# A change to a kernel

A Trainium2 kernel in raw Bass. Each change is traced through the code before it is run; then its result is given, and at the end why.

## The inputs

From the reference program:

~~~python
kernel_name = 'mk_cond_resid_d1_seqx_r2_6b83ad'
~~~

The reference program's inputs, by name, type and shape:

~~~text
x: float32 [16, 512, 512]
itok_BxS_0_999: int32 [16, 512]
itok_BxS_0_4: int32 [16, 512]
cond_512: float32 [16, 256]
cond_64: float32 [16, 64]
fside_Bx32_0: float32 [16, 32]
mask_BxS_ik0: int32 [16, 512]
L0_cond_pw_g: float32 [500, 512]
L0_cond_pw_b: float32 [500, 512]
L0_cond_cp_g: float32 [5, 512]
L0_cond_cp_b: float32 [5, 512]
L0_cond_tm_g: float32 [5, 512]
L0_cond_tm_b: float32 [5, 512]
L0_cond_ms_g: float32 [3, 512]
L0_cond_ms_b: float32 [3, 512]
L0_cond_mem_W1: float32 [256, 512]
L0_cond_mem_b1: float32 [512]
L0_cond_mem_W2: float32 [512, 512]
L0_cond_mem_b2: float32 [512]
L0_cond_mem_g: float32 [512]
L0_cond_mem_be: float32 [512]
L0_cond_noi_W1: float32 [64, 512]
L0_cond_noi_b1: float32 [512]
L0_cond_noi_W2: float32 [512, 512]
L0_cond_noi_b2: float32 [512]
L0_cond_noi_g: float32 [512]
L0_cond_noi_be: float32 [512]
L0_cond_res_W1: float32 [32, 512]
L0_cond_res_b1: float32 [512]
L0_cond_res_W2: float32 [512, 512]
L0_cond_res_b2: float32 [512]
L0_cond_res_g: float32 [512]
L0_cond_res_be: float32 [512]
L0_cond_int_W1: float32 [3072, 512]
L0_cond_int_b1: float32 [512]
L0_cond_int_W2: float32 [512, 512]
L0_cond_int_b2: float32 [512]
L0_cond_int_g: float32 [512]
L0_cond_int_be: float32 [512]
L0_cond_aw: float32 [6]
~~~

## The kernel

This version passes the check below. Parts that the changes do not touch are left out, as marked.

~~~python
from contextlib import ExitStack
import numpy as np
import concourse.bass as bass
from concourse import mybir
from concourse.alu_op_type import AluOpType as ALU
BATCHES, TOKENS, D = 16, 512, 512
P = 128
TT = TOKENS // P
FT = D // P
KT = 4 * FT
PAIRS = KT // 2
SLOTS = 4
STAGE = 6
EPS = 1e-5
NETS = 3
NB = NETS * BATCHES
ORDER = [("x", f) for f in range(FT)]
for _f in range(FT):
    ORDER += [("t", _f), ("s", _f)]
ORDER += [("h", f) for f in range(FT)]
# ... lines 21 to 27 stand in the diff
    x_v = x.rearrange("b (p t) d -> b p t d", t=TT)
    out_v = out.rearrange("b (p t) d -> b p t d", t=TT)
    stats_dram = nc.dram_tensor("token_stats", (2, P, 2 * TT), f32, kind="Internal").ap()
    with ExitStack() as ctx:
        def sb(name, shape, dt=f32):
            return ctx.enter_context(nc.sbuf_tensor(name, shape, dt))
        def sem(name):
            return ctx.enter_context(nc.semaphore(name))
# ... lines 36 to 40 left out
        r_sb = sb("r_sb", [P, TT, D])
# ... lines 42 to 44 left out
        cat_lo = sb("cat_lo", [P, SLOTS, 2, TOKENS], f32r)
        with ExitStack() as prologue:
# ... lines 47 to 55 stand in the diff
            z_sb = before.enter_context(nc.sbuf_tensor("z_sb", [P, FT, TOKENS], f32))
        hid_lo = sb("hid_lo", [P, FT, TOKENS], f32r)
        w1_hi = sb("w1_hi", [P, KT, D], f32r)
        w1_lo = sb("w1_lo", [P, KT, D], f32r)
        w2_hi = sb("w2_hi", [P, FT, D], f32r)
        w2_lo = sb("w2_lo", [P, FT, D], f32r)
        class_tab = sb("class_tab", [P, 2, D], f32r)
        class_bias = sb("class_bias", [P, D], f32r)
        onehot = sb("onehot", [P, TOKENS], f32r)
# ... lines 65 to 71 stand in the diff
        batch_bias = sb("batch_bias", [P, FT, BATCHES])
        row_ids = sb("row_ids", [P, BATCHES * 2 * TT], i32)
# ... lines 74 to 76 left out
        minus_half = sb("minus_half", [P, TT])
        eps_col = sb("eps_col", [P, TT])
# ... lines 79 to 88 left out
        yrs = sb("yrs", [P, TT])
        fst = sb("fst", [P, TT, 6])
# ... lines 91 to 99 stand in the diff
            return v.rearrange("p (a b) -> p a b", b=dims[0]) if dims else v
# ... lines 101 to 117 stand in the diff
        dve_used = sem("dve_used")
        act_used = sem("act_used")
        half_ready = sem("half_ready")
        cols_cleared = sem("cols_cleared")
# ... lines 122 to 126 left out
        sum_lo_done = sem("sum_lo_done")
        tab_hi_done = sem("tab_hi_done")
        tables_ready = sem("tables_ready")
        cols_ready = sem("cols_ready")
# ... lines 131 to 144 stand in the diff
        ids_in = sem("ids_in")
        stats_out = sem("stats_out")
# ... lines 147 to 191 left out
        biased = sem("biased")
        hid_done = sem("hid_done")
        second_done = sem("second_done")
        def wait(eng, s, value):
            if not isinstance(value, int) or value > 0:
                eng.wait_ge(s, value)
        tiles = []
        def add(tensor, row, rows=P):
# ... lines 200 to 216 stand in the diff
            return order.index(n) + 1
        def stage_wait(eng, n):
            eng.wait_ge(stage_in[n % STAGE], 16 * (n // STAGE + 1))
        def released(eng, n):
            if n in PE_TILES:
                eng.wait_ge(pe_used, count(PE_TILES, n))
            if n in ACT_TILES:
                eng.wait_ge(act_used, count(ACT_TILES, n))
            if n in DVE_TILES:
                eng.wait_ge(dve_used, count(DVE_TILES, n))
# ... lines 227 to 230 left out
        def _(sp):
            def load_x(b):
                wait(sp, ymul, TT * b)
                sp.dma_start(x_sb[:, :, :], x_v[b]).then_inc(x_in, 16)
# ... lines 235 to 241 left out
            def spread_stats(b):
# ... lines 243 to 246 left out
                wait(sp, centred, b)
                wait(sp, scaled_ready, b)
# ... lines 249 to 252 left out
            def store(b, t):
                sp.wait_ge(added[t], 16 * (b + 1))
                sp.dma_start(out_v[b][:, t, :], r_sb[:, t, :]).then_inc(stored[t], 16)
            def stage_load(n):
                src, rows_in_tile = tiles[n]
                if n >= STAGE:
                    released(sp, n - STAGE)
# ... lines 260 to 282 stand in the diff
                    load_ids(b + 1)
                    load_xT(b + 1)
                if not first:
# ... lines 286 to 301 left out
        def _(pool):
# ... lines 303 to 307 left out
            def x_rstd(b):
# ... lines 309 to 324 left out
            def spread_first():
# ... lines 326 to 353 left out
            def gather_class(b, t):
                pool.wait_ge(ymul, TT * b + t + 1)
                pool.nop(nofuse=True)
                pool.indirect_dma_start(pw_rows[:, t, 0:D], None, cp[:, :],
                                        bass.IndirectOffsetOnAxis(ap=class_now[:, t:t + 1], axis=0)
                                        ).then_inc(class_rows_in[t], 16)
            def y_rstd(b, t):
                rstd(yaggr, TT * b + t + 1, yve, yve_done, yrs, yrs_done, ymv, slice(t, t + 1), TT * b + t + 1)
            def out_rstd(b, t):
                rstd(faggr, TT * b + t + 1, fve, fve_done, frs, frs_done, fmv, slice(t, t + 1), TT * b + t + 1)
            def add_x(b, t):
                pool.wait_ge(out_ready, TT * b + t + 1)
                pool.nop(nofuse=True)
                pool.dma_start(r_sb[:, t, :], x_v[b][:, t, :], accum_op=ALU.add).then_inc(added[t], 16)
            def sum_low(k):
                pool.wait_ge(sum_hi_done, k + 1)
# ... lines 370 to 405 stand in the diff
                    gather(b + 1, 0)
                    gather(b + 1, 1)
                if not first:
# ... lines 409 to 415 left out
                    class_ids(b + 1)
                if not first:
# ... lines 418 to 425 stand in the diff
                    add_x(b - 1, 1)
# ... lines 427 to 446 left out
        def _(act):
            def sum_first(k):
                n = SUM[k][0]
                stage_wait(act, n)
                wait(act, sum_lo_done, k - 1)
                act.activation(w_sum[k % 2], stage[n % STAGE], ACT.Copy, scale=w_mix[:, 2:3]).then_inc(act_used, 1)
            def sum_high(k):
                act.wait_ge(dve_used, count(DVE_TILES, SUM[k][2]))
                act.activation(w1_hi[:, k, :], w_sum[k % 2], ACT.Copy).then_inc(sum_hi_done, 1)
            def w_high(i):
                n, j = MOD[i - FT], SOURCE[ORDER[i][0]]
                stage_wait(act, n)
                act.activation(w1_hi[:, i, :], stage[n % STAGE], ACT.Copy, scale=w_mix[:, j:j + 1]).then_inc(act_used, 1)
            def w2_high(k):
                stage_wait(act, W2[k])
# ... lines 462 to 471 stand in the diff
                wait(act, used, 6 * (b - 1) + 5 + i)
                act.activation(cat_hi[:, slot(i), :, :], xc[:, 2 * i:2 * i + 2, :], ACT.Copy).then_inc(x_hi_done, 1)
            def ts_high(b, j):
                act.wait_ge(v_done, FT * b + j + 1)
                act.activation(cat_hi[:, slot(TS0 + j), :, :], v_ring[:, slot(TS0 + j), :, :], ACT.Copy).then_inc(ts_hi_done, 1)
            def h_high(b, i):
                act.wait_ge(filled, 6 * b + FT + i + 1)
                act.wait_ge(used, 6 * b + 3 + i)
                act.activation(cat_hi[:, slot(H0 + i), :, :], made_ps[:, :, :], ACT.Copy).then_inc(h_hi_done, 1)
            def y_hat(b, t):
                act.wait_ge(yscaled, TT * b + t + 1)
                act.wait_ge(yrs_done, TT * b + t + 1)
                act.activation(y_sb[:, t, :], y_sb[:, t, :], ACT.Copy, scale=yrs[:, t:t + 1]).then_inc(yhat_done, 1)
            def hidden(b, h):
                act.wait_ge(hid_done, FT * b + h + 1)
                wait(act, second_done, TT * b)
                act.activation(z_sb[:, h, :], hid_ps[:, h, :], ACT.Silu,
                               bias=batch_bias[:, h, bass.ds(b, 1)]).then_inc(z_done, 1)
            def hidden_high(b, i):
                act.wait_ge(z_done, FT * b + 2 * i + 2)
                act.activation(hid_hi[:, 2 * i:2 * i + 2, :], z_sb[:, 2 * i:2 * i + 2, :], ACT.Copy).then_inc(hid_hi_done, 1)
# ... lines 493 to 530 stand in the diff
                x_high(1, 1)
# ... lines 532 to 563 left out
        def _(dve):
            def link(ins):
                links[0] += 1
                ins.then_inc(dve_chain, 1)
                dve.wait_ge(dve_chain, links[0])
            def x_stats(b, t):
                if t == 0:
                    dve.wait_ge(x_in, 16 * (b + 1))
                dve.bn_stats(xst[:, t, :], x_sb[:, t, :]).then_inc(xstat, 1)
                dve.wait_ge(xstat, TT * b + t + 1)
                dve.nop(nofuse=True)
                dve.bn_aggr(xmv[:, t, :], xst[:, t, :]).then_inc(xaggr, 1)
            def x_low(b, i):
                dve.wait_ge(x_hi_done, 2 * b + i + 1)
                dve.tensor_tensor(cat_lo[:, slot(i), :, :], xc[:, 2 * i:2 * i + 2, :],
                                  cat_hi[:, slot(i), :, :].bitcast(f32), ALU.subtract).then_inc(x_lo_done, 1)
# ... lines 580 to 585 left out
            def centre(b):
                dve.wait_ge(x_lo_done, 2 * (b + 1))
                stats_here(b)
                mean = stats_bc[:, :, 0, :].rearrange("q p t -> q t p").unsqueeze(1).to_broadcast([P, FT, TT, P])
                v = xc[:, :, :].rearrange("q f (t p) -> q f t p", t=TT)
                dve.tensor_tensor(v, v, mean, ALU.subtract).then_inc(centred, 1)
# ... lines 592 to 598 stand in the diff
                stats_here(b)
                wait(dve, filled, 6 * (b - 1) + FT)
                dve.scalar_tensor_tensor(scaled[:, :].rearrange("q (t p) -> q t p", t=TT),
                                         ids_sb[:, :].rearrange("q (t p) -> q t p", t=TT), cls_val[:, 0:1],
                                         stats_bc[:, :, 1, :].rearrange("q p t -> q t p"),
                                         ALU.is_equal, ALU.mult).then_inc(scaled_ready, 1)
            def ts_mult(b, j):
# ... lines 606 to 608 left out
                if j < 2:
                    wait(dve, hid_done, FT * b)
# ... lines 611 to 614 left out
            def ts_low(b, j):
                dve.wait_ge(ts_hi_done, FT * b + j + 1)
                dve.tensor_tensor(cat_lo[:, slot(TS0 + j), :, :], v_ring[:, slot(TS0 + j), :, :],
                                  cat_hi[:, slot(TS0 + j), :, :].bitcast(f32), ALU.subtract).then_inc(ts_lo_done, 1)
            def h_low(b, i):
                dve.wait_ge(h_hi_done, 2 * b + i + 1)
                dve.tensor_tensor(cat_lo[:, slot(H0 + i), :, :], made_ps[:, :, :],
                                  cat_hi[:, slot(H0 + i), :, :].bitcast(f32), ALU.subtract).then_inc(h_lo_done, 1)
            def y_mul(b, t):
                dve.wait_ge(rows_in[t], 16 * (b + 1))
                dve.wait_ge(xrs_done, b + 1)
                wait(dve, filled, 6 * b)
                dve.scalar_tensor_tensor(y_sb[:, t, :], x_sb[:, t, :], xmv[:, t, 0:1], pw_rows[:, t, 0:D],
                                         ALU.subtract, ALU.mult).then_inc(ymul, 1)
            def y_add(b, t):
# ... lines 630 to 638 left out
            def y_norm(b, t):
                n = TT * b + t + 1
                dve.wait_ge(yaggr, n)
                dve.wait_ge(class_rows_in[t], 16 * (b + 1))
                dve.scalar_tensor_tensor(y_sb[:, t, :], y_sb[:, t, :], ymv[:, t, 0:1], pw_rows[:, t, 0:D],
                                         ALU.subtract, ALU.mult).then_inc(yscaled, 1)
# ... lines 645 to 668 left out
            def sum_blocks(k):
                dve.wait_ge(act_used, k + 1)
                for j in (1, 2):
                    n = SUM[k][j]
                    stage_wait(dve, n)
                    dve.scalar_tensor_tensor(w_sum[k % 2], stage[n % STAGE], w_mix[:, 2 + j:3 + j], w_sum[k % 2],
                                             ALU.mult, ALU.add).then_inc(dve_used, 1)
                    dve.wait_ge(dve_used, 2 * k + j)
            def w_low(i):
                n, j = MOD[i - FT], SOURCE[ORDER[i][0]]
                dve.wait_ge(act_used, count(ACT_TILES, n))
                dve.scalar_tensor_tensor(w1_lo[:, i, :], stage[n % STAGE], w_mix[:, j:j + 1],
                                         w1_hi[:, i, :].bitcast(f32), ALU.mult, ALU.subtract).then_inc(dve_used, 1)
# ... lines 682 to 686 left out
            def class_columns():
# ... lines 688 to 692 left out
                for cols, at, shift in groups:
                    for base in (HI, AGAIN):
                        dve.tensor_copy(cols[:, :, base + at:base + at + 5], shift).then_inc(cols_ready, 1)
                dve.wait_ge(cols_ready, 6)
                for cols, at, shift in groups:
                    dve.tensor_tensor(cols[:, :, LO + at:LO + at + 5], shift,
                                      cols[:, :, HI + at:HI + at + 5].bitcast(f32),
                                      ALU.subtract).then_inc(cols_ready, 1)
            def class_rows():
                dve.wait_ge(class_summed, 1)
                link(dve.tensor_copy(class_bias[:, :], o_ps[:, 1, :]))
# ... lines 704 to 733 stand in the diff
            links = [0]
            dve.wait_ge(small_in, 16)
            link(dve.reduce_max(w_tmp[:, 1:2], w_mix, AX.X))
            dve.tensor_scalar(w_tmp[:, 0:1], w_tmp[:, 1:2], -1.0, None, ALU.mult).then_inc(mix_max, 1)
            dve.wait_ge(mix_exp, 1)
            link(dve.reduce_sum(w_tmp[:, 2:3], w_mix, AX.X))
            link(dve.reciprocal(w_tmp[:, 3:4], w_tmp[:, 2:3]))
# ... lines 741 to 809 stand in the diff
                y_norm(1, 0)
                y_norm(1, 1)
# ... lines 812 to 870 left out
        def _(pe):
            def nets_hidden(n):
# ... lines 873 to 875 left out
                for h in range(FT):
                    i = n * FT + h
                    for c in parts:
                        depth = tiles[NET[c]][1]
                        ins = pe.matmul(o_ps[:, 0, i * BATCHES:(i + 1) * BATCHES],
                                        stage[NET[c] % STAGE][0:depth, h * P:(h + 1) * P], sT[0:depth, c, :],
                                        start=(c == parts[0]), stop=(c == parts[-1]))
                ins.then_inc(pe_used, len(parts))
            def class_sum(i):
                if i == 0:
                    pe.wait_ge(cols_ready, 9)
                pe.wait_ge(dve_used, count(DVE_TILES, MOD[i]))
                pe.matmul(o_ps[:, 1, :], class_cols[:, i, :], w1_hi[:, FT + i, :], start=(i == 0), stop=False)
                ins = pe.matmul(o_ps[:, 1, :], class_cols[:, i, :], w1_lo[:, FT + i, :], start=False, stop=(i == MODS - 1))
                if i == MODS - 1:
                    ins.then_inc(class_summed, 1)
# ... lines 892 to 920 stand in the diff
                    pe.wait_ge(scaled_ready, b + 1)
                    if isinstance(b, int) and b == 0:
                        pe.wait_ge(tables_ready, 1)
                else:
                    pe.wait_ge(v_done, FT * b + j)
                for i in range(2):
                    ins = pe.matmul(made_ps[:, i, :], class_tab[:, i, j * P:(j + 1) * P], scaled[:, :],
                                    start=True, stop=True)
                ins.then_inc(filled, 1)
            def fill_h(b, i):
# ... lines 931 to 935 left out
                for half in range(2):
                    f = 2 * i + half
                    for t in range(TT):
                        ins = pe.transpose(made_ps[:, half, t * P:(t + 1) * P], y_sb[:, t, f * P:(f + 1) * P], ident)
                ins.then_inc(filled, 1)
            def first_part(k, h, start=False):
                hi, lo = cat_hi[:, slot(k // 2), k % 2, :], cat_lo[:, slot(k // 2), k % 2, :]
                cols = slice(h * P, (h + 1) * P)
                acc = hid_ps[:, h, :]
                pe.matmul(acc, w1_hi[:, k, cols], hi, start=start, stop=False)
                pe.matmul(acc, w1_hi[:, k, cols], lo, start=False, stop=False)
                return pe.matmul(acc, w1_lo[:, k, cols], hi, start=False, stop=(k == KT - 1))
            def bias(h, start):
                return pe.matmul(hid_ps[:, h, :], class_bias[:, h * P:(h + 1) * P], onehot[:, :], start=start, stop=False)
            def pair_ready(b, n):
                if n < TS0:
                    pe.wait_ge(x_lo_done, 2 * b + n + 1)
                elif n < H0:
                    pe.wait_ge(ts_lo_done, FT * b + n - TS0 + 1)
            def pair(b, n):
                pair_ready(b, n)
                for k in (2 * n, 2 * n + 1):
                    if isinstance(b, int) and b == 0:
                        pe.wait_ge(dve_used, count(DVE_TILES, MOD[k - FT]))
                    for h in range(FT):
                        ins = first_part(k, h)
                ins.then_inc(used, 1)
            def first_pair(b):
                pair_ready(b, 0)
                pe.wait_ge(onehot_ready, b + 1)
                for h in range(FT):
                    pe.wait_ge(z_done, FT * (b - 1) + h + 1)
                    bias(h, start=True)
                    first_part(0, h)
                    ins = first_part(1, h)
# ... lines 971 to 976 stand in the diff
                        ins = first_part(k, h, start=(k == 0))
                    if k % 2:
                        ins.then_inc(used, 1)
            def half_pair(b, n, half):
                if half == 0:
                    pair_ready(b, n)
                for h in range(FT):
                    ins = first_part(2 * n + half, h)
                if half:
                    ins.then_inc(used, 1)
            def last_pairs(b, h):
                if h == 0:
                    pe.wait_ge(h_lo_done, 2 * b + 1)
                first_part(KT - 4, h)
                first_part(KT - 3, h)
# ... lines 992 to 1001 stand in the diff
                for k in range(FT):
                    pe.matmul(acc, hid_hi[:, k, cols], w2_hi[:, k, :], start=(k == 0), stop=False)
                    pe.matmul(acc, hid_lo[:, k, cols], w2_hi[:, k, :], start=False, stop=False)
# ... lines 1005 to 1045 stand in the diff
                fill(b, 2)
                pair(b, 2)
                second(b - 1, 1)
                fill(b, 3)
# ... lines 1050 to 1067 left out
_NETS = ["mem", "noi", "res"]
def kernel(**inputs):
# ... lines 1070 to 1073 left out
    def put(name, a):
        a = np.ascontiguousarray(a)
        arrays[name] = a
        return nc.dram_tensor(name, a.shape, mybir.dt.from_np(a.dtype), kind="ExternalInput").ap()
    def given(name):
        return np.asarray(inputs[name])
    def cond(name):
        return given("L0_cond_" + name)
    def by_column(ids):
        return ids.reshape(BATCHES, P, TT).transpose(0, 2, 1).reshape(BATCHES, 1, TOKENS)
    def cols(v):
        return v.reshape(FT, P).T
    def turned(tab):
        t = tab.T.reshape(FT, P, -1).transpose(1, 0, 2)
        return np.pad(t, ((0, 0), (0, 0), (0, 5 - t.shape[2]))).reshape(P, -1)
    def features_first(v):
# ... lines 1090 to 1102 stand in the diff
        class_of=class_of,
        b1T=np.concatenate([cols(cond(n + "_b1")) for n in _NETS], axis=1),
# ... lines 1105 to 1116 stand in the diff
    args = dict(
        x=put("x", xs),
        xT=put("xT", xs.reshape(BATCHES, P, TT, FT, P).transpose(0, 4, 3, 2, 1).reshape(BATCHES, P, FT * TOKENS)),
        ids=put("ids", np.where((np.arange(P) % 32 < SCL)[:, None], by_column(cls), by_column(scl))),
        pid=put("pid", np.stack([pathway.reshape(BATCHES, P, TT), cls.reshape(BATCHES, P, TT)], axis=2)
# ... lines 1122 to 1130 stand in the diff
        int_W1=put("int_W1", cond("int_W1")), int_W2=put("int_W2", cond("int_W2")),
        out=nc.dram_tensor("out", (BATCHES, TOKENS, D), mybir.dt.float32, kind="ExternalOutput").ap(),
    )
    build(nc, **args)
    r = run_bass_kernel_spmd(nc, [arrays], core_ids=[0])
    return r.results[0]["out"]
~~~

## The check

Each version is built for the chip and then run in the instruction-level simulator with its race detector on. The run must end, and the outputs must be finite and agree with the reference within bounds. A version can fail by a data race, a semaphore race, a deadlock, NaN or inf, wrong values, a read of memory that it has not written, or a refusal by the build. The simulator fills memory that was never written with NaN and refuses most reads of bytes that still belong to an earlier tile.

## Change 1, to the kernel above

~~~diff
--- before.py
+++ after.py
@@ -21,7 +21,7 @@
 MODS = KT - FT
 TS0, H0 = 2, 6
 HI, LO, AGAIN, SCL = 0, 32, 64, 16
-def build(nc, x, xT, ids, pid, small, small_at, scales, rows, net_vecs, pw, cp, W1s, W2s, int_W1, int_W2, out):
+def build(nc, x, xT, ids, pid, small, small_at, tm_g, ms_g, rows, pw, cp, W1s, W2s, int_W1, int_W2, out):
     f32, f32r, i32 = mybir.dt.float32, mybir.dt.float32r, mybir.dt.int32
     ACT = mybir.ActivationFunctionType
     AX = mybir.AxisListType
@@ -47,9 +47,14 @@
             def scratch(name, shape, dt=f32):
                 return prologue.enter_context(nc.sbuf_tensor(name, shape, dt))
             class_cols = scratch("class_cols", [P, MODS, P], f32r)
-            net_h = scratch("net_h", [NB, D])
             stage_more = scratch("stage_more", [P, 2, D])
-            net_hidT = scratch("net_hidT", [P, NETS * FT, NB])
+            net_hidT = scratch("net_hidT", [P, NETS * FT, BATCHES])
+            net_v = scratch("net_v", [P, FT, NB])
+            net_sq = scratch("net_sq", [P, FT, NB])
+            net_ve = scratch("net_ve", [P, NB])
+            net_rs = scratch("net_rs", [P, NB])
+            net_half = scratch("net_half", [P, NB])
+            mean_of = scratch("mean_of", [P, P])
             mT = scratch("mT", [P, FT, NB])
         hid_hi = sb("hid_hi", [P, FT, TOKENS], f32r)
         with ExitStack() as before:
@@ -65,7 +70,6 @@
         scaled = sb("scaled", [P, TOKENS], f32r)
         ids_sb = sb("ids_sb", [P, TOKENS], i32)
         o_sb = sb("o_sb", [P, 2, D])
-        net_be = sb("net_be", [NB, D])
         rows_bc = sb("rows_bc", [P, 3, D])
         b2_bc, g_bc, be_bc = [rows_bc[:, i, :] for i in range(3)]
         small_sb = sb("small_sb", [P, small.shape[1]])
@@ -91,9 +95,8 @@
         fmv = sb("fmv", [P, TT, 2])
         fve = sb("fve", [P, TT])
         frs = sb("frs", [P, TT])
-        nst = sb("nst", [P, 6])
-        nmv = sb("nmv", [P, 2])
-        nrs = sb("nrs", [P, 2])
+        net_gw = sb("net_gw", [P, FT, NETS])
+        net_bew = sb("net_bew", [P, FT, NETS])
         def part(name, *dims):
             at, n = small_at[name]
             v = small_sb[:, at:at + n]
@@ -101,17 +104,16 @@
         w_mix, ident, cls_val = part("aw"), part("identity"), part("class_of")
         b1_cols, ib1_cols = part("b1T"), part("ib1T")
         sT, shifts = part("sT", BATCHES), part("shifts", 5)
-        stage = [r_sb[:, i, :] for i in range(TT)] + [stage_more[:, 0, :], stage_more[:, 1, :]]
+        net_b2, net_g, net_be = part("net_b2", NETS), part("net_g", NETS), part("net_be", NETS)
+        stage = [r_sb[:, 0, :], r_sb[:, 1, :], stage_more[:, 0, :], stage_more[:, 1, :], r_sb[:, 2, :], r_sb[:, 3, :]]
         w_sum = [y_sb[:, 0, :], y_sb[:, 1, :]]
         tab_raw = y_sb[:, 2:4, :]
-        net_rows = [o_sb[0:NB, 0, :], o_sb[0:NB, 1, :], net_be[:, :]]
         hid_ps = ctx.enter_context(nc.psum_tensor("hid_ps", [P, FT, D], f32))
         made_ps = ctx.enter_context(nc.psum_tensor("made_ps", [P, 2, TOKENS], f32))
         o_ps = ctx.enter_context(nc.psum_tensor("o_ps", [P, 2, D], f32))
         small_in = sem("small_in")
         rows_bc_in = sem("rows_bc_in")
         row_ids_in = sem("row_ids_in")
-        net_rows_in = sem("net_rows_in")
         table_in = sem("table_in")
         stage_in = [sem(f"stage_in{i}") for i in range(STAGE)]
         pe_used = sem("pe_used")
@@ -131,14 +133,16 @@
         class_summed = sem("class_summed")
         class_bias_ready = sem("class_bias_ready")
         net_silu = sem("net_silu")
-        net_stats = sem("net_stats")
-        net_ve = sem("net_ve")
-        net_rs = sem("net_rs")
-        m_rows = sem("m_rows")
-        net_turned = sem("net_turned")
+        tab_cleared = sem("tab_cleared")
+        net_v_done = sem("net_v_done")
+        net_meaned = sem("net_meaned")
+        net_centred = sem("net_centred")
+        net_squared = sem("net_squared")
+        net_var_done = sem("net_var_done")
+        net_ve_done = sem("net_ve_done")
+        net_rs_done = sem("net_rs_done")
+        batch_summed = sem("batch_summed")
         mT_ready = sem("mT_ready")
-        batch_rows = sem("batch_rows")
-        batch_turned = sem("batch_turned")
         batch_bias_ready = sem("batch_bias_ready")
         x_in = sem("x_in")
         xT_in = sem("xT_in")
@@ -200,17 +204,12 @@
             tiles.append((tensor[row:row + rows, :], rows))
             return len(tiles) - 1
         SOURCE = {"h": 0, "t": 1, "s": 5}
+        NET = [add(W1s[0], c * P) for c in range(2)] + [add(W1s[n], 0, W1s[n].shape[0]) for n in (1, 2)]
+        NETW2 = [add(W2s[n], k * P) for n in range(NETS) for k in range(FT)]
         SUM = [[add(int_W1, j * D + k * P) for j in (2, 3, 4)] for k in range(FT)]
-        MOD, NET = [], []
-        for i, (kind, f) in enumerate(ORDER[FT:]):
-            if i == 6:
-                NET += [add(W1s[0], c * P) for c in range(2)]
-                NET += [add(W1s[n], 0, W1s[n].shape[0]) for n in (1, 2)]
-            MOD.append(add(int_W1, SOURCE[kind] * D + f * P))
-        NETW2 = [add(W2s[n], k * P) for n in range(NETS) for k in range(FT)]
+        MOD = [add(int_W1, SOURCE[kind] * D + f * P) for kind, f in ORDER[FT:]]
         W2 = [add(int_W2, k * P) for k in range(FT)]
-        BIAS = [add(int_W1, j * D + k * P) for k in range(FT) for j in (2, 3, 4)]
-        PE_TILES = NET + NETW2 + BIAS
+        PE_TILES = NET + NETW2 + [n for s in SUM for n in s]
         ACT_TILES = [s[0] for s in SUM] + MOD + W2
         DVE_TILES = [n for s in SUM for n in s[1:]] + MOD + W2
         def count(order, n):
@@ -260,23 +259,23 @@
                 sp.dma_start(stage[n % STAGE][0:rows_in_tile, :], src).then_inc(stage_in[n % STAGE], 16)
             sp.dma_start(small_sb[:, :], small).then_inc(small_in, 16)
             for n in range(len(tiles)):
-                if n == 3:
+                if n == NETW2[0]:
+                    sp.wait_ge(tab_cleared, 1)
+                    for base in (HI, LO, AGAIN):
+                        sp.dma_start(tab_raw[base:base + 5, 0, :], tm_g).then_inc(table_in, 16)
+                        sp.dma_start(tab_raw[base + SCL:base + SCL + 3, 1, :], ms_g).then_inc(table_in, 16)
+                if n == NETW2[9]:
+                    load_x(0)
+                if n == SUM[0][0]:
                     load_xT(0)
-                if n == 6:
-                    load_x(0)
-                if n == 9:
                     load_ids(0)
-                    sp.dma_start(tab_raw, scales).then_inc(table_in, 16)
                     sp.dma_start(row_ids[:, :], pid).then_inc(row_ids_in, 16)
-                if n == NETW2[0]:
-                    for i in range(3):
-                        sp.dma_start(net_rows[i], net_vecs[:, i, :]).then_inc(net_rows_in, 16)
-                    sp.dma_start(rows_bc[:, :, :], rows.partition_broadcast(P)).then_inc(rows_bc_in, 16)
                 if n == W2[0]:
                     load_x(1)
                     load_xT(1)
                     load_ids(1)
                 stage_load(n)
+            sp.dma_start(rows_bc[:, :, :], rows.partition_broadcast(P)).then_inc(rows_bc_in, 16)
             def chunk(b, first=False, last=False):
                 if not (first or last):
                     load_x(b + 1)
@@ -370,36 +369,35 @@
                 pool.tensor_tensor(w1_lo[:, k, :], w_sum[k % 2], w1_hi[:, k, :].bitcast(f32),
                                    ALU.subtract).then_inc(sum_lo_done, 1)
             def net_rstd():
-                pool.wait_ge(net_stats, 1)
-                pool.tensor_tensor(nrs[0:NB, 0:1], nmv[0:NB, 1:2], eps_col[0:NB, 0:1], ALU.add).then_inc(net_ve, 1)
-                pool.wait_ge(net_ve, 1)
-                pool.tensor_tensor(nrs[0:NB, 1:2], nrs[0:NB, 0:1], minus_half[0:NB, 0:1], ALU.pow).then_inc(net_rs, 1)
+                pool.wait_ge(net_ve_done, 1)
+                pool.tensor_tensor(net_rs[:, :], net_ve[:, :], net_half[:, :], ALU.pow).then_inc(net_rs_done, 1)
+            pool.memset(tab_raw, 0.0).then_inc(tab_cleared, 1)
             pool.memset(class_cols[:, :, :].bitcast(f32), 0.0).then_inc(cols_cleared, 1)
-            pool.memset(net_hidT[:, :, :], 0.0).then_inc(cols_cleared, 1)
+            pool.memset(mean_of[:, :], 1.0 / D).then_inc(cols_cleared, 1)
             pool.memset(minus_half[:, :], -0.5).then_inc(half_ready, 1)
+            pool.memset(net_half[:, :], -0.5).then_inc(half_ready, 1)
             pool.memset(eps_col[:, :], EPS).then_inc(half_ready, 1)
             pool.memset(split_by[:, :], 4097.0).then_inc(half_ready, 1)
-            pool.wait_ge(half_ready, 3)
-            sum_low(0)
-            sum_low(1)
+            pool.wait_ge(half_ready, 4)
+            pool.wait_ge(tab_hi_done, 1)
+            pool.tensor_tensor(class_tab[LO:LO + 32, :, :], tab_raw[LO:LO + 32, :, :],
+                               class_tab[LO:LO + 32, :, :].bitcast(f32), ALU.subtract).then_inc(tables_ready, 1)
+            pool.wait_ge(tables_ready, 1)
+            x_rstd(0)
+            spread_first()
+            net_rstd()
+            pool.wait_ge(net_rs_done, 1)
+            for k in range(FT):
+                sum_low(k)
             pool.wait_ge(row_ids_in, 16)
             path_ids(0)
             class_ids(0)
             for t in range(TT):
                 gather(0, t)
-            sum_low(2)
-            x_rstd(0)
-            spread_first()
-            sum_low(3)
-            pool.wait_ge(tab_hi_done, 1)
-            pool.wait_ge(sum_lo_done, FT)
-            pool.tensor_tensor(class_tab[LO:LO + 32, :, :], tab_raw[LO:LO + 32, :, :],
-                               class_tab[LO:LO + 32, :, :].bitcast(f32), ALU.subtract).then_inc(tables_ready, 1)
-            for half in range(2):
-                for t in (2 * half, 2 * half + 1):
-                    gather_class(0, t)
-                for t in (2 * half, 2 * half + 1):
-                    y_rstd(0, t)
+            for t in range(TT):
+                gather_class(0, t)
+            for t in range(TT):
+                y_rstd(0, t)
             def chunk(b, first=False, last=False):
                 if not last:
                     path_ids(b + 1)
@@ -418,8 +416,6 @@
                     out_rstd(b - 1, 0)
                     add_x(b - 1, 0)
                     out_rstd(b - 1, 1)
-                if first:
-                    net_rstd()
                 if not last:
                     x_rstd(b + 1)
                 if not first:
@@ -462,10 +458,8 @@
                 act.activation(w2_hi[:, k, :], stage[W2[k] % STAGE], ACT.Copy).then_inc(act_used, 1)
             def nets_silu():
                 act.wait_ge(pe_used, count(PE_TILES, NET[-1]))
-                act.wait_ge(cols_cleared, 2)
                 for i in range(NETS * FT):
-                    n = i // FT
-                    act.activation(net_hidT[:, i, n * BATCHES:(n + 1) * BATCHES], o_ps[:, 0, i * BATCHES:(i + 1) * BATCHES],
+                    act.activation(net_hidT[:, i, :], o_ps[:, 0, i * BATCHES:(i + 1) * BATCHES],
                                    ACT.Silu, bias=b1_cols[:, i:i + 1]).then_inc(net_silu, 1)
             def x_high(b, i):
                 act.wait_ge(xT_in, 16 * (b + 1))
@@ -493,38 +487,38 @@
             act.wait_ge(mix_max, 1)
             act.activation(w_mix, w_mix, ACT.Exp, bias=w_tmp[:, 0:1]).then_inc(mix_exp, 1)
             act.wait_ge(mix_ready, 1)
+            act.wait_ge(table_in, 16 * 6)
+            act.activation(class_tab[:, :, :], tab_raw, ACT.Copy).then_inc(tab_hi_done, 1)
+            nets_silu()
+            x_high(0, 0)
             sum_first(0)
+            x_high(0, 1)
             sum_first(1)
             sum_high(0)
-            x_high(0, 0)
             sum_first(2)
             sum_high(1)
-            act.wait_ge(table_in, 16)
-            act.activation(class_tab[:, :, :], tab_raw, ACT.Copy).then_inc(tab_hi_done, 1)
             sum_first(3)
             sum_high(2)
-            x_high(0, 1)
             sum_high(3)
-            w_high(4)
-            w_high(5)
             def first_chunk():
+                w_high(4)
+                w_high(5)
+                w_high(6)
                 ts_high(0, 0)
-                w_high(6)
                 w_high(7)
+                w_high(8)
                 ts_high(0, 1)
-                w_high(8)
                 w_high(9)
+                w_high(10)
                 ts_high(0, 2)
-                y_hat(0, 0)
-                y_hat(0, 1)
-                nets_silu()
-                w_high(10)
                 w_high(11)
+                w_high(12)
                 ts_high(0, 3)
-                for i in range(12, KT):
-                    w_high(i)
-                y_hat(0, 2)
-                y_hat(0, 3)
+                w_high(13)
+                w_high(14)
+                for t in range(TT):
+                    y_hat(0, t)
+                w_high(15)
                 h_high(0, 0)
                 x_high(1, 0)
                 h_high(0, 1)
@@ -592,7 +586,8 @@
             def onehots(b):
                 dve.wait_ge(ids_in, 16 * (b + 1))
                 if isinstance(b, int) and b == 1:
-                    dve.wait_ge(biased, 1)
+                    dve.wait_ge(biased, FT - 1)
+                    dve.wait_ge(hid_done, 1)
                 else:
                     wait(dve, used, 6 * (b - 1) + 1)
                 dve.tensor_scalar(onehot[:, :], ids_sb[:, :], cls_val[:, 0:1], None, ALU.is_equal).then_inc(onehot_ready, 1)
@@ -704,30 +699,35 @@
                 dve.tensor_tensor(class_bias[AGAIN:AGAIN + 32, :], o_ps[AGAIN:AGAIN + 32, 1, :],
                                   class_bias[AGAIN:AGAIN + 32, :].bitcast(f32),
                                   ALU.subtract).then_inc(class_bias_ready, 1)
-            def nets_stats():
+            def net_cols(v):
+                return v.unsqueeze(3).to_broadcast([P, FT, NETS, BATCHES])
+            def by_net(v):
+                return v.rearrange("p f (n b) -> p f n b", b=BATCHES)
+            def nets_weights():
+                mix = w_mix[:, 2:2 + NETS].unsqueeze(1).to_broadcast([P, FT, NETS])
+                link(dve.tensor_tensor(net_gw[:, :, :], net_g, mix, ALU.mult))
+                link(dve.tensor_tensor(net_bew[:, :, :], net_be, mix, ALU.mult))
+            def nets_centre():
                 dve.wait_ge(pe_used, count(PE_TILES, NETW2[-1]))
-                dve.wait_ge(net_rows_in, 16 * 3)
-                link(dve.tensor_tensor(net_h[:, :], o_ps[0:NB, 0, :], net_rows[0], ALU.add))
-                link(dve.bn_stats(nst[0:NB, :], net_h[:, :]))
-                dve.bn_aggr(nmv[0:NB, :], nst[0:NB, :]).then_inc(net_stats, 1)
-            def nets_norm():
-                dve.wait_ge(net_rs, 1)
-                link(dve.tensor_scalar(net_h[:, :], net_h[:, :], nmv[0:NB, 0:1], nrs[0:NB, 1:2],
-                                       ALU.subtract, ALU.mult))
-                link(dve.tensor_tensor(net_h[:, :], net_h[:, :], net_rows[1], ALU.mult))
-                dve.tensor_tensor(net_h[:, :], net_h[:, :], net_rows[2], ALU.add).then_inc(m_rows, 1)
-            def nets_weigh():
-                dve.wait_ge(net_turned, 1)
-                turned = o_ps[:, 0, 0:FT * NB].rearrange("p (k q) -> p k q", q=NB)
-                for n in range(NETS):
-                    cols = slice(BATCHES * n, BATCHES * (n + 1))
-                    dve.tensor_scalar(mT[:, :, cols], turned[:, :, cols], w_mix[:, 2 + n:3 + n], None,
-                                      ALU.mult).then_inc(mT_ready, 1)
-            def batch_copy():
-                dve.wait_ge(pe_used, len(PE_TILES))
-                dve.tensor_copy(net_h[0:BATCHES, :], o_ps[0:BATCHES, 1, :]).then_inc(batch_rows, 1)
+                dve.tensor_tensor(by_net(net_v[:, :, :]), by_net(hid_ps[:, :, 0:NB]), net_cols(net_b2),
+                                  ALU.add).then_inc(net_v_done, 1)
+                dve.wait_ge(net_v_done, 1)
+                dve.wait_ge(net_meaned, 1)
+                mean = o_ps[:, 1, 0:NB].unsqueeze(1).to_broadcast([P, FT, NB])
+                dve.tensor_tensor(net_v[:, :, :], net_v[:, :, :], mean, ALU.subtract).then_inc(net_centred, 1)
+                dve.wait_ge(net_centred, 1)
+                dve.tensor_tensor(net_sq[:, :, :], net_v[:, :, :], net_v[:, :, :], ALU.mult).then_inc(net_squared, 1)
+                dve.wait_ge(net_var_done, 1)
+                dve.tensor_scalar(net_ve[:, :], o_ps[:, 1, 2 * NB:3 * NB], EPS, None, ALU.add).then_inc(net_ve_done, 1)
+            def nets_finish():
+                dve.wait_ge(net_rs_done, 1)
+                rs = net_rs[:, :].unsqueeze(1).to_broadcast([P, FT, NB])
+                link(dve.tensor_tensor(net_v[:, :, :], net_v[:, :, :], rs, ALU.mult))
+                link(dve.tensor_tensor(by_net(net_v[:, :, :]), by_net(net_v[:, :, :]), net_cols(net_gw[:, :, :]), ALU.mult))
+                dve.tensor_tensor(by_net(mT[:, :, :]), by_net(net_v[:, :, :]), net_cols(net_bew[:, :, :]),
+                                  ALU.add).then_inc(mT_ready, 1)
             def add_b1():
-                dve.wait_ge(batch_turned, 1)
+                dve.wait_ge(batch_summed, 1)
                 for h in range(FT):
                     dve.tensor_scalar(batch_bias[:, h, :], o_ps[:, 0, h * BATCHES:(h + 1) * BATCHES],
                                       ib1_cols[:, h:h + 1], None, ALU.add).then_inc(batch_bias_ready, 1)
@@ -741,69 +741,66 @@
             dve.tensor_scalar(w_mix, w_mix, w_tmp[:, 3:4], None, ALU.mult).then_inc(mix_ready, 1)
             dve.wait_ge(mix_ready, 1)
             def first_chunk():
-                sum_blocks(0)
-                sum_blocks(1)
-                x_low(0, 0)
-                sum_blocks(2)
+                nets_weights()
+                class_columns()
                 for t in range(TT):
                     x_stats(0, t)
+                nets_centre()
+                x_low(0, 0)
+                nets_finish()
+                sum_blocks(0)
+                x_low(0, 1)
+                sum_blocks(1)
+                sum_blocks(2)
+                onehots(0)
                 sum_blocks(3)
-                x_low(0, 1)
-                class_columns()
-                onehots(0)
                 centre(0)
                 ts_mult(0, 0)
                 w_low(4)
                 w_low(5)
                 ts_low(0, 0)
                 w_low(6)
+                w_low(7)
                 ts_mult(0, 1)
-                w_low(7)
+                add_b1()
+                ts_low(0, 1)
+                w_low(8)
+                w_low(9)
                 dve.wait_ge(sum_lo_done, FT)
                 dve.wait_ge(tables_ready, 1)
                 y_mul(0, 0)
                 y_mul(0, 1)
-                ts_low(0, 1)
-                w_low(8)
                 ts_mult(0, 2)
-                w_low(9)
+                y_mul(0, 2)
+                y_mul(0, 3)
+                ts_low(0, 2)
+                w_low(10)
+                w_low(11)
                 y_add(0, 0)
                 y_add(0, 1)
-                ts_low(0, 2)
-                y_norm(0, 0)
-                y_norm(0, 1)
-                w_low(10)
                 ts_mult(0, 3)
-                w_low(11)
-                y_mul(0, 2)
-                y_mul(0, 3)
+                y_add(0, 2)
                 ts_low(0, 3)
-                w_low(12)
-                y_add(0, 2)
-                w_low(13)
                 y_add(0, 3)
-                w_low(14)
-                y_norm(0, 2)
-                w_low(15)
-                y_norm(0, 3)
+                for t in range(TT):
+                    y_norm(0, t)
+                for i in range(12, KT):
+                    w_low(i)
+                x_stats(1, 0)
+                x_stats(1, 1)
+                h_low(0, 0)
+                x_stats(1, 2)
+                x_stats(1, 3)
                 class_rows()
-                h_low(0, 0)
-                for t in range(TT):
-                    x_stats(1, t)
-                nets_stats()
+                h_low(0, 1)
                 x_low(1, 0)
-                h_low(0, 1)
-                nets_norm()
+                x_low(1, 1)
                 for k in range(FT):
                     w2_low(k)
-                nets_weigh()
-                onehots(1)
-                x_low(1, 1)
-                centre(1)
-                batch_copy()
                 y_mul(1, 0)
                 y_mul(1, 1)
-                add_b1()
+                onehots(1)
+                centre(1)
                 dve.wait_ge(rows_bc_in, 16)
                 y_add(1, 0)
                 y_add(1, 1)
@@ -892,29 +889,35 @@
             def nets_output(i):
                 if i == 0:
                     pe.wait_ge(net_silu, NETS * FT)
+                n, k = i // FT, i % FT
                 stage_wait(pe, NETW2[i])
-                pe.matmul(o_ps[0:NB, 0, :], net_hidT[:, i, :], stage[NETW2[i] % STAGE], start=(i == 0),
-                          stop=(i == NETS * FT - 1)).then_inc(pe_used, 1)
-            def nets_turn():
-                pe.wait_ge(m_rows, 1)
-                for k in range(FT):
-                    ins = pe.transpose(o_ps[:, 0, k * NB:(k + 1) * NB], net_h[:, k * P:(k + 1) * P], ident[0:NB, 0:NB])
-                ins.then_inc(net_turned, 1)
+                for f in range(FT):
+                    ins = pe.matmul(hid_ps[:, f, n * BATCHES:(n + 1) * BATCHES],
+                                    stage[NETW2[i] % STAGE][:, f * P:(f + 1) * P], net_hidT[:, i, :],
+                                    start=(k == 0), stop=(k == FT - 1))
+                ins.then_inc(pe_used, 1)
+            def nets_moments():
+                pe.wait_ge(cols_cleared, 2)
+                pe.wait_ge(net_v_done, 1)
+                for f in range(FT):
+                    ins = pe.matmul(o_ps[:, 1, 0:NB], mean_of[:, :], net_v[:, f, :], start=(f == 0), stop=(f == FT - 1))
+                ins.then_inc(net_meaned, 1)
+                pe.wait_ge(net_squared, 1)
+                for f in range(FT):
+                    ins = pe.matmul(o_ps[:, 1, 2 * NB:3 * NB], mean_of[:, :], net_sq[:, f, :],
+                                    start=(f == 0), stop=(f == FT - 1))
+                ins.then_inc(net_var_done, 1)
             def batch_sum(i):
                 if i == 0:
-                    pe.wait_ge(mT_ready, NETS)
-                    pe.wait_ge(class_bias_ready, 1)
+                    pe.wait_ge(mT_ready, 1)
                 k, j = i // NETS, i % NETS
-                stage_wait(pe, BIAS[i])
-                pe.matmul(o_ps[0:BATCHES, 1, :], mT[:, k, BATCHES * j:BATCHES * (j + 1)],
-                          stage[BIAS[i] % STAGE], start=(i == 0),
-                          stop=(i == NETS * FT - 1)).then_inc(pe_used, 1)
-            def batch_turn():
-                pe.wait_ge(batch_rows, 1)
-                for k in range(FT):
-                    ins = pe.transpose(o_ps[:, 0, k * BATCHES:(k + 1) * BATCHES],
-                                       net_h[0:BATCHES, k * P:(k + 1) * P], ident[0:BATCHES, 0:BATCHES])
-                ins.then_inc(batch_turned, 1)
+                stage_wait(pe, SUM[k][j])
+                for f in range(FT):
+                    ins = pe.matmul(o_ps[:, 0, f * BATCHES:(f + 1) * BATCHES],
+                                    stage[SUM[k][j] % STAGE][:, f * P:(f + 1) * P],
+                                    mT[:, k, BATCHES * j:BATCHES * (j + 1)], start=(i == 0 and f == 0),
+                                    stop=(i == NETS * FT - 1), skip_group_check=True)
+                ins.then_inc(pe_used, 1)
             def fill(b, j):
                 if j == 0:
                     wait(pe, h_lo_done, 2 * b)
@@ -971,6 +974,11 @@
                 ins.then_inc(used, 1)
             def x_pairs():
                 for k in range(FT):
+                    for j in range(NETS):
+                        batch_sum(NETS * k + j)
+                    if k == FT - 1:
+                        pe.wait_ge(pe_used, len(PE_TILES))
+                        fill(0, 0)
                     pe.wait_ge(sum_lo_done, k + 1)
                     pe.wait_ge(x_lo_done, k // 2 + 1)
                     for h in range(FT):
@@ -992,10 +1000,18 @@
                 if h == 0:
                     pe.wait_ge(h_lo_done, 2 * b + 2)
                 first_part(KT - 2, h)
-                first_part(KT - 1, h).then_inc(hid_done, 1)
+                ins = first_part(KT - 1, h)
+                if h == 0 and isinstance(b, int) and b == 0:
+                    pe.wait_ge(class_bias_ready, 1)
+                    for i in range(1, FT):
+                        bias(i, start=False).then_inc(biased, 1)
+                    ins = bias(0, start=False)
+                ins.then_inc(hid_done, 1)
             def second(b, t):
                 if t == 0:
                     pe.wait_ge(hid_lo_done, 2 * (b + 1))
+                    if isinstance(b, int) and b == 0:
+                        pe.wait_ge(dve_used, len(DVE_TILES))
                 wait(pe, o_done, TT * b + t - 1)
                 cols = slice(t * P, (t + 1) * P)
                 acc = o_ps[:, t % 2, :]
@@ -1005,41 +1021,34 @@
                     ins = pe.matmul(acc, hid_hi[:, k, cols], w2_lo[:, k, :], start=False, stop=(k == FT - 1))
                 ins.then_inc(second_done, 1)
             def first_chunk():
+                for n in range(NETS):
+                    nets_hidden(n)
+                for i in range(NETS * FT):
+                    nets_output(i)
+                nets_moments()
                 x_pairs()
-                fill(0, 0)
                 fill(0, 1)
                 pair(0, 2)
                 fill(0, 2)
                 pair(0, 3)
-                for n in range(NETS):
-                    nets_hidden(n)
                 fill(0, 3)
                 pair(0, 4)
                 for i in range(8):
                     class_sum(i)
+                pair(0, 5)
                 fill_h(0, 0)
-                pair(0, 5)
                 for i in range(8, MODS):
                     class_sum(i)
                 fill_h(0, 1)
-                for i in range(NETS * FT):
-                    nets_output(i)
-                pe.wait_ge(class_bias_ready, 1)
                 for h in range(FT):
-                    ins = bias(h, start=False)
-                ins.then_inc(biased, 1)
-                last_pairs(0, 0)
-                last_pairs(0, 1)
-                nets_turn()
-                last_pairs(0, 2)
-                for i in range(NETS * FT):
-                    batch_sum(i)
-                last_pairs(0, 3)
-                batch_turn()
-                pe.wait_ge(dve_used, len(DVE_TILES))
+                    last_pairs(0, h)
             def chunk(b):
-                fill(b, 0)
-                first_pair(b)
+                if isinstance(b, int) and b == 1:
+                    first_pair(b)
+                    fill(b, 0)
+                else:
+                    fill(b, 0)
+                    first_pair(b)
                 fill(b, 1)
                 pair(b, 1)
                 second(b - 1, 0)
@@ -1090,13 +1099,13 @@
         t = v.T
         t = np.pad(t, ((0, -len(t) % P), (0, 0)))
         return t.reshape(-1, P, BATCHES).transpose(1, 0, 2).reshape(P, -1)
+    def net_columns(v):
+        return np.stack([cols(cond(n + v)) for n in _NETS], axis=2).reshape(P, -1)
     class_of = np.full((P, 1), -1.0, np.float32)
-    scales = np.zeros((P, 2, D), np.float32)
     for base in (HI, LO, AGAIN):
-        for i, (name, at) in enumerate((("tm_g", base), ("ms_g", base + SCL))):
+        for name, at in (("tm_g", base), ("ms_g", base + SCL)):
             n = len(cond(name))
             class_of[at:at + n, 0] = np.arange(n)
-            scales[at:at + n, i] = cond(name)
     pieces = dict(
         aw=np.broadcast_to(cond("aw"), (P, 6)),
         identity=np.eye(P, dtype=np.float32),
@@ -1105,12 +1114,12 @@
         ib1T=cols(cond("int_b1")),
         sT=np.concatenate([features_first(given(n)) for n in ("cond_512", "cond_64", "fside_Bx32_0")], axis=1),
         shifts=np.concatenate([turned(cond(n)) for n in ("tm_b", "ms_b", "cp_b")], axis=1),
+        net_b2=net_columns("_b2"), net_g=net_columns("_g"), net_be=net_columns("_be"),
     )
     small_at, at = {}, 0
     for name, piece in pieces.items():
         small_at[name] = (at, piece.shape[1])
         at += piece.shape[1]
-    net_vecs = np.stack([np.stack([cond(n + v) for v in ("_b2", "_g", "_be")]) for n in _NETS])
     cls, scl = given("itok_BxS_0_4"), given("mask_BxS_ik0")
     pathway = given("itok_BxS_0_999")
     xs = given("x")
@@ -1122,9 +1131,8 @@
                 .transpose(1, 0, 2, 3).reshape(P, BATCHES * 2 * TT)),
         cp=put("cp", cond("cp_g")),
         small=put("small", np.concatenate(list(pieces.values()), axis=1)), small_at=small_at,
-        scales=put("scales", scales),
+        tm_g=put("tm_g", cond("tm_g")), ms_g=put("ms_g", cond("ms_g")),
         rows=put("rows", np.stack([cond("int_b2"), cond("int_g"), cond("int_be")])),
-        net_vecs=put("net_vecs", np.repeat(net_vecs, BATCHES, axis=0)),
         pw=put("pw", np.concatenate([cond("pw_g"), cond("pw_b")], axis=1)),
         W1s=[put(n + "_W1", cond(n + "_W1")) for n in _NETS],
         W2s=[put(n + "_W2", cond(n + "_W2")) for n in _NETS],
~~~

### Trace

1. Hunks in order.
- Signature: `scales, net_vecs` become `tm_g, ms_g`.
- Scratch: `net_h` goes; `net_v`, `net_sq`, `net_ve`, `net_rs`, `net_half`, `mean_of` come, and `net_hidT` shrinks to 16 columns.
- `net_be`, `nst`, `nmv`, `nrs` go; `net_gw`, `net_bew` and three parts of `small_sb` come. `stage` slots are permuted.
- Semaphores: `net_rows_in`, `net_turned`, `batch_rows`, `batch_turned` and others go; `tab_cleared`, `net_v_done` through `net_rs_done`, and `batch_summed` come.
- Tile order becomes NET, NETW2, SUM, MOD, W2; BIAS now reuses the SUM tiles.
- SP: six small table DMAs, and the loads move.
- Pool: clears `tab_raw`, new `net_rstd`, new order.
- ACT: `nets_silu` early, new order.
- DVE: `onehots` waits, features-first norm functions, `add_b1` wait, new order.
- PE: features-first nets, `nets_moments`, `batch_sum` in `o_ps` bank 0, `fill(0, 0)` inside `x_pairs`, class bias inside `last_pairs`.
- Host: pieces and arguments to match.

2. Does the scratch still fit under the buffers that reuse its bytes? In bytes per partition: `class_cols` 6144, `stage_more` 4096, `net_hidT` 768, `net_v` 768, `net_sq` 768, three of 192, `mean_of` 512, `mT` 768, total 14400. `hid_hi` and `z_sb` cover 16384, so `w1_hi` is not reached. The first writer on top is `hidden(0, h)`, behind `act.wait_ge(hid_done, ...)`. Before that PE has passed `class_sum(11)`, which waits for `count(DVE_TILES, MOD[11])`. The last `stage_more` tiles are n = 38 and 39 (slots 2, 3), MOD[10] and MOD[11], so their reads are finished. W2 tiles 40..43 use slots 4, 5, 0, 1, all in `r_sb`. Closed.

3. Tile numbers: NET 0..3, NETW2 4..15, SUM 16..27, MOD 28..39, W2 40..43. `len(PE_TILES)` is 4 + 12 + 12 = 28. At n = 4 SP waits `tab_cleared`, which Pool's first memset raises; six DMAs bring `table_in` to 96, matching `act.wait_ge(table_in, 16 * 6)`. The zero fill comes from `pool.memset(tab_raw, 0.0)`. The row counts 5 and 3 of the host arrays are printed in the input list. `half_ready` gets four increments and Pool waits for 4.

4. Start of PE. `nets_hidden` reads `sT` in `small_sb`. Formerly `x_pairs` came first, ordered after `small_in` through DVE. Does the new first PE work wait for `small_in`? Lines 873-875 and 1050-1067 are left out, so a wait there cannot be excluded. The Trainium skill's DMA page says completion is not FIFO per issuing engine. This remains a possible race, undecided.

5. Net output. For i = 0, k = 0, four matmuls write `hid_ps[:, f, 0:16]`, one bank each, with `start`; i = 1..3 accumulate. At i = 4 a new `start` clears the bits of each bank, but group 0 is complete and its data stays, as the Trainium skill's PSUM page describes. At i = 11 `pe_used` is 16, which is what `nets_centre` waits for. `net_v_done` reaches 1 before PE enters `x_pairs` and overwrites `hid_ps`. Closed.

6. Moments. PE: `net_v_done`, four matmuls, `net_meaned`; DVE: subtract, `net_centred`, square, `net_squared`; PE: four matmuls into columns 96..143, `net_var_done`; DVE: `net_ve_done`; Pool: `net_rs_done`; DVE: `mT_ready`. Each of these names has both a `then_inc` and a `wait_ge`. Pool reaches `net_rstd` after `x_rstd(0)` and `spread_first`, and the statistics they use come from `x_stats(0, t)`, ahead of `nets_centre` on DVE. No cycle shows.

7. `batch_sum`. Only i = 0, f = 0 starts; it clears the bits of `o_ps` bank 0, so f = 1..3 overwrite at i = 0 and accumulate afterwards. ACT's reads of that bank ended before `net_silu` reached 12. Values are sound. Each call ends in `ins.then_inc(pe_used, 1)`; i = 11 takes `pe_used` to 28.

8. The consumer of that sum is `add_b1`: `dve.wait_ge(batch_summed, 1)`. Who raises `batch_summed`? The removed block ended in `ins.then_inc(batch_turned, 1)`, answering the old `dve.wait_ge(batch_turned, 1)`. In the new text the name stands at `batch_summed = sem("batch_summed")` and in the wait. `batch_sum` increments only `pe_used`. `x_pairs` at k = 3 runs `pe.wait_ge(pe_used, len(PE_TILES))` followed at once by `fill(0, 0)`, with no increment attached; `fill` raises `filled`. `nets_moments` raises `net_meaned` and `net_var_done`.

9. Could an omitted line raise it? The semaphore is created by an added line and does not exist in the version before. An unchanged line cannot use it, and every added line is printed. So its value stays 0.

10. Is the wait reached? DVE `first_chunk`: after `sum_blocks(3)`, `onehots(0)` already ran, then `centre(0)`, `ts_mult(0, 0)` needing `fill(0, 0)`, `w_low(4)`, `w_low(5)`, `ts_low(0, 0)`, `w_low(6)`, `w_low(7)`, `ts_mult(0, 1)`, then `add_b1()`. Nothing makes it conditional. DVE stops there: `ts_low(0, 1)` never runs, so PE's `pair(0, 3)` waits for `ts_lo_done` at 2 for ever, and ACT stalls for `v_done` at 3 or for tiles. SP stalls too, as `w_low(8)` onward release no slots. The program cannot end.

11. Remaining places. `onehots(1)` waits `biased` 3 and `hid_done` 1; `last_pairs(0, 0)` raises three `biased` and then attaches `hid_done` to the last `bias(0)`, so the class bias would be in before the read of `onehot` is released. `chunk(1)` puts `first_pair` before `fill`, consistent with the later `onehots(1)`. `second(0, 0)` carries the `dve_used` wait that left `first_chunk`. These would hold if reached, as far as the order of the handoffs goes.

12. Ranking. The unraised `batch_summed` is certain on every schedule and needs no unseen line. The `sT` order of step 4 would be met earlier, but depends on left-out lines. The forecast is a hang with DVE held in `add_b1`.

Verdict before the run: it deadlocks (chance of passing: 3 in 100).

### Result

The version deadlocked.

~~~text
DeadlockException: Deadlock detected!
simulate(): machine quiescent with 18 timeline(s) still parked — deadlock:
  core 0 I-1291: parked on SemWait { wait: SyncWait { sync_type: semaphore, id: 135, ant_name: Some("batch_summed"), wait_mode: sem_ge_imm, wait_value: Some(1), wait_reg: None }, receive_overhead_ns: 7 }
  core 0 I-152: parked on SemWait { wait: SyncWait { sync_type: semaphore, id: 111, ant_name: Some("dve_used"), wait_mode: sem_ge_imm, wait_value: Some(13), wait_reg: None }, receive_overhead_ns: 0 }
  core 0 I-2304: parked on SemWait { wait: SyncWait { sync_type: semaphore, id: 179, ant_name: Some("ts_lo_done"), wait_mode: sem_ge_imm, wait_value: Some(2), wait_reg: None }, receive_overhead_ns: 12 }
  core 0 I-364: parked on SemWait { wait: SyncWait { sync_type: semaphore, id: 181, ant_name: Some("ymul"), wait_mode: sem_ge_imm, wait_value: Some(1), wait_reg: None }, receive_overhead_ns: 8 }
  core 0 I-919: parked on SemWait { wait: SyncWait { sync_type: semaphore, id: 178, ant_name: Some("v_done"), wait_mode: sem_ge_imm, wait_value: Some(3), wait_reg: None }, receive_overhead_ns: 8 }
[cut]
~~~

## Why change 1 failed

Another version passed the same check. Against the failing version (the hunks that bear on the fault; 3 others are left out):

~~~diff
--- before.py
+++ after.py
@@ -141,7 +141,6 @@
         net_var_done = sem("net_var_done")
         net_ve_done = sem("net_ve_done")
         net_rs_done = sem("net_rs_done")
-        batch_summed = sem("batch_summed")
         mT_ready = sem("mT_ready")
         batch_bias_ready = sem("batch_bias_ready")
         x_in = sem("x_in")
@@ -727,7 +726,7 @@
                 dve.tensor_tensor(by_net(mT[:, :, :]), by_net(net_v[:, :, :]), net_cols(net_bew[:, :, :]),
                                   ALU.add).then_inc(mT_ready, 1)
             def add_b1():
-                dve.wait_ge(batch_summed, 1)
+                dve.wait_ge(pe_used, len(PE_TILES))
                 for h in range(FT):
                     dve.tensor_scalar(batch_bias[:, h, :], o_ps[:, 0, h * BATCHES:(h + 1) * BATCHES],
                                       ib1_cols[:, h:h + 1], None, ALU.add).then_inc(batch_bias_ready, 1)
~~~

`add_b1` begins with `dve.wait_ge(batch_summed, 1)`. The semaphore is created by `batch_summed = sem("batch_summed")`, and nothing increments it: `batch_sum` ends in `ins.then_inc(pe_used, 1)` only. The removed `batch_turn` raised `batch_turned`; the new wait has no such partner.

I-1291 is parked on `batch_summed` at 1. The other printed waits follow from DVE stopping there:
- `pair(0, 3)` needs `ts_lo_done` at 2, but `ts_low(0, 1)` stands after `add_b1()`.
- `ts_high(0, 2)` needs `v_done` at 3.
- `gather_class(0, 0)` needs `ymul` at 1.
- SP needs `dve_used` at 13. The four `sum_blocks` give 8 and `w_low(4)` to `w_low(7)` give 4, so it stays at 12.

The repair deletes the semaphore and waits with `dve.wait_ge(pe_used, len(PE_TILES))`. The count is 4 + 12 + 12 = 28, which only the last `batch_sum` reaches. That is the producer's own completion, so it cures the fault.

The deciding rule comes from the code: a wait for 1 on a semaphore with no increment is never met. A chip would hang as well.

The trace in hindsight. The forecast was right. Step 8 decided it, with step 9 excluding an unseen increment and step 10 showing that the wait is unconditional. 

The recounts agree: 14400 scratch bytes, `pe_used` 16 and then 28, and `ts_lo_done` at 2. Step 10's choice "for `v_done` at 3 or for tiles" is settled by the message as `v_done`.

Step 4 rested on left-out lines. In this run PE got past `nets_hidden` to `pair(0, 3)`, and the printed part of the message names no race. The printed hunks of the passing version do not touch that place, but three hunks are left out, so its pass alone does not settle the `sT` doubt. Step 11's "These would hold if reached" was not run in this version.

To carry over. When a change replaces a handoff and renames its semaphore, search for the `then_inc` behind every new `wait_ge`; here the new name had a declaration and a wait but no increment.
